# A change to a kernel

A Trainium2 kernel in Tile for eight cores. Each change is traced through the code before it is run; then its result is given, and at the end why.

## The inputs

From the reference program:

~~~python
kernel_name = 'mk_adj_preln_d2_adj_r2_cf1188'
~~~

The reference program's inputs, by name, type and shape, before any split over the cores:

~~~text
x: bfloat16 [2048, 512]
adj: bfloat16 [2048, 2048]
L1_gnn_W: bfloat16 [8, 512, 64]
L1_gnn_a1: bfloat16 [8, 64]
L1_gnn_a2: bfloat16 [8, 64]
L1_gnn_W1: bfloat16 [256, 512]
L1_gnn_b1: bfloat16 [256]
L1_gnn_W2: bfloat16 [128, 256]
L1_gnn_b2: bfloat16 [128]
L1_gnn_W3: bfloat16 [256, 128]
L1_gnn_b3: bfloat16 [256]
L1_gnn_W4: bfloat16 [512, 256]
L1_gnn_b4: bfloat16 [512]
~~~

## The kernel

This version passes the check below.

~~~python
import contextlib
from concourse import mybir
import concourse.bass as bass
BF = mybir.dt.bfloat16
F32 = mybir.dt.float32
ALU = mybir.AluOpType
AF = mybir.ActivationFunctionType
AX = mybir.AxisListType
GROUPS = [list(range(8))]
K1 = 9
P1 = 11
def input_shard_spec():
    return {}
def kernel(tc, ins, outs):
    nc = tc.nc
    V, A, P, T = nc.vector, nc.scalar, nc.gpsimd, nc.tensor
    x, adj = ins["x"], ins["adj"]
    out = outs[0]
    A.preload_act_table_set("natural_log_exp_and_others")
    def gather(dst, src, i):
        inc = cc.remote_dma_broadcast_einops(dst, src, remote_sem=cc.sems[i], repeat="R p f -> S p R f")
        cc.wait_inc(cc.sems[i], inc, acquire=[dst])
    with contextlib.ExitStack() as es:
        sb = es.enter_context(tc.sbuf_pool(name="sb", bufs=1))
        pt = es.enter_context(tc.psum_pool(name="pt", bufs=2))
        pm = es.enter_context(tc.psum_pool(name="pm", bufs=3))
        pa = es.enter_context(tc.psum_pool(name="pa", bufs=2))
        po = es.enter_context(tc.psum_pool(name="po", bufs=1))
        stat = sb.tile([128, 8, 4], F32, name="stat")
        zf = [sb.tile([128, 8, 512], BF, name=f"zf{t}") for t in range(2)]
        dall = sb.tile([128, 8, 32], F32, name="dall")
        wst = [sb.tile([128, 8, 2, 4, 66], BF, name=f"wst{g}") for g in range(2)]
        ust = [sb.tile([128, 8, 4, 66], BF, name=f"ust{g}") for g in range(2)]
        fin = [sb.tile([128, 8, 512], BF, name=f"fin{t}") for t in range(2)]
        cc = es.enter_context(tc.collective(replica_groups=GROUPS, sems=10,
                                            shared_outs=[stat[:], zf[0][:], zf[1][:], dall[:], wst[0][:], wst[1][:],
                                                         ust[0][:], ust[1][:], fin[0][:], fin[1][:]]))
        ET = mybir.EngineType
        es.enter_context(tc.manual_schedule(engines={ET.PE, ET.Activation, ET.DVE, ET.Pool}))
        ident = sb.tile([128, 128], BF, name="ident")
        onesf = sb.tile([128, 128], BF, name="onesf")
        zeros = sb.tile([128, 512], BF, name="zeros")
        P.memset(onesf[:], 1.0)
        P.affine_select(ident[:], onesf[:], pattern=[[-1, 128]], compare_op=ALU.is_equal, fill=0.0,
                        base=0, channel_multiplier=1)
        V.memset(zeros[:], 0.0)
        epst = sb.tile([128, 1], F32, name="epst")
        V.memset(epst[:], 1e-5)
        l0_cm = tc.sbuf_pool(name="l0", bufs=1)
        l0 = l0_cm.__enter__()
        row0 = nc.sync.partition_id() * 256
        arow = l0.tile([128, 2, 2048], BF, name="arow")
        acol = l0.tile([128, 16, 256], BF, name="acol")
        xo = sb.tile([128, 2, 512], BF, name="xo")
        xf = l0.tile([128, 16, 512], BF, name="xf")
        nc.sync.dma_start(out=xo[:], in_=x[bass.ds(row0, 256), :].rearrange("(t p) f -> p t f", p=128))
        for q in range(4):
            nc.sync.dma_start(out=arow[:, :, q * 512:(q + 1) * 512],
                              in_=adj[bass.ds(row0, 256), q * 512:(q + 1) * 512].rearrange("(t p) m -> p t m", p=128))
        for q in range(4):
            nc.sync.dma_start(out=acol[:, q * 4:(q + 1) * 4, :],
                              in_=adj[q * 512:(q + 1) * 512, bass.ds(row0, 256)].rearrange("(k p) n -> p k n", p=128))
        def load_x(q):
            nc.sync.dma_start(out=xf[:, q * 4:(q + 1) * 4, :],
                              in_=x[q * 512:(q + 1) * 512, :].rearrange("(k p) f -> p k f", p=128))
        for q in range(3):
            load_x(q)
        st = sb.tile([128, 2, 6], F32, name="st")
        mv = sb.tile([128, 2, 2], F32, name="mv")
        for t in range(2):
            V.bn_stats(st[:, t, :], xo[:, t, :])
            V.bn_aggr(mv[:, t, :], st[:, t, :])
        vare = sb.tile([128, 2], F32, name="vare")
        nmean = sb.tile([128, 2], F32, name="nmean")
        V.tensor_scalar(vare[:], mv[:, :, 1], 1e-5, None, op0=ALU.add)
        V.tensor_scalar(nmean[:], mv[:, :, 0], -1.0, None, op0=ALU.mult)
        rsum = sb.tile([128, 2, 5], F32, name="rsum")
        V.memset(rsum[:, :, 4:5], 1.0)
        junk = l0.tile([128, 2, 512], BF, name="junk")
        at = sb.tile([128, 16, 256], BF, name="at")
        sp = l0.tile([128, 16, 256], BF, name="sp")
        rs = sb.tile([128, 2], F32, name="rs")
        for q in range(4):
            A.activation(junk[:, 0, :], arow[:, 0, q * 512:(q + 1) * 512], AF.Copy, scale=0.5, accum_out=rsum[:, 0, q:q + 1])
            V.tensor_scalar(junk[:, 1, :], arow[:, 1, q * 512:(q + 1) * 512], 0.5, 0.0, op0=ALU.mult, op1=ALU.add,
                            accum_out=rsum[:, 1, q:q + 1])
            tp = pt.tile([128, 4, 256], BF, name="tp", tag="tp")
            for kk in range(4):
                for t in range(2):
                    k = q * 4 + kk
                    T.transpose(tp[:, kk, t * 128:(t + 1) * 128], arow[:, t, k * 128:(k + 1) * 128], ident[:])
            if q % 2:
                V.tensor_copy(at[:, q * 4:(q + 1) * 4, :], tp[:])
            else:
                A.copy(at[:, q * 4:(q + 1) * 4, :], tp[:])
        V.tensor_reduce(rs[:], rsum[:], axis=AX.X, op=ALU.add)
        degp = pm.tile([128, 2], F32, name="degp", tag="mm")
        T.matmul(degp[:], lhsT=zeros[:, 0:128], rhs=zeros[:, 0:2], start=True, stop=False, skip_group_check=True)
        for q in range(4):
            for k in range(q * 4, q * 4 + 4):
                for t in range(2):
                    T.matmul(degp[:, t:t + 1], lhsT=acol[:, k, t * 128:(t + 1) * 128], rhs=onesf[:, 0:1], start=False,
                             stop=k == 15, skip_group_check=True)
            if q < 3:
                V.tensor_tensor(sp[:, q * 4:(q + 1) * 4, :], at[:, q * 4:(q + 1) * 4, :], acol[:, q * 4:(q + 1) * 4, :], op=ALU.add)
        deg = sb.tile([128, 2], F32, name="deg")
        qq_ = sb.tile([128, 2], F32, name="qq_")
        pay = sb.tile([128, 2, 2], F32, name="pay")
        dinv = sb.tile([128, 2], F32, name="dinv")
        dhal = sb.tile([128, 2], F32, name="dhal")
        V.scalar_tensor_tensor(deg[:], degp[:], 0.5, rs[:], op0=ALU.mult, op1=ALU.add)
        V.scalar_tensor_tensor(qq_[:], deg[:], 1e-30, vare[:], op0=ALU.max, op1=ALU.mult)
        A.activation(dinv[:], vare[:], AF.Ln)
        A.activation(qq_[:], qq_[:], AF.Ln)
        A.activation(qq_[:], qq_[:], AF.Exp, scale=-0.5)
        A.activation(dinv[:], dinv[:], AF.Exp, scale=0.5)
        V.scalar_tensor_tensor(pay[:, :, 0], deg[:], 0.0, qq_[:], op0=ALU.is_gt, op1=ALU.mult)
        V.tensor_mul(pay[:, :, 1], nmean[:], pay[:, :, 0])
        gather(stat[:], pay[:].rearrange("p t c -> p (t c)"), 0)
        V.tensor_copy(xf[:, 12, 0:1], pay[:, 0, 0:1])
        V.tensor_tensor(sp[:, 12:16, :], at[:, 12:16, :], acol[:, 12:16, :], op=ALU.add)
        load_x(3)
        wsb = sb.tile([128, 4, 8, 64], BF, name="wsb")
        ab = sb.tile([128, 2, 512], BF, name="ab")
        w1 = sb.tile([128, 2, 512], BF, name="w1")
        w2 = sb.tile([128, 256], BF, name="w2")
        w3 = sb.tile([128, 2, 128], BF, name="w3")
        w4 = sb.tile([128, 4, 256], BF, name="w4")
        bb = sb.tile([128, 8], BF, name="bb")
        b4 = sb.tile([128, 512], BF, name="b4")
        for tl in (wsb[:, 0, 0, 0:1], wsb[:, 1, 0, 0:1], wsb[:, 2, 0, 0:1], wsb[:, 3, 0, 0:1], ab[:, 0, 0:1], ab[:, 1, 0:1],
                   w1[:, 0, 0:1], w2[:, 0:1], w3[:, 0, 0:1], w4[:, 0, 0:1], bb[:, 0:1], bb[:, 2:3], bb[:, 3:4], b4[:, 0:1]):
            P.tensor_copy(tl, pay[:, 0, 0:1])
        for kt in range(4):
            nc.sync.dma_start(out=wsb[:, kt], in_=ins["L1_gnn_W"][:, kt * 128:(kt + 1) * 128, :].rearrange("h p d -> p h d"))
        nc.sync.dma_start(out=ab[:, 0, :], in_=ins["L1_gnn_a1"][:, :].flatten().partition_broadcast(128))
        nc.sync.dma_start(out=ab[:, 1, :], in_=ins["L1_gnn_a2"][:, :].flatten().partition_broadcast(128))
        nc.sync.dma_start(out=w1[:], in_=ins["L1_gnn_W1"][:, :].rearrange("(t p) f -> p t f", p=128))
        nc.sync.dma_start(out=w2[:], in_=ins["L1_gnn_W2"][:, :])
        nc.sync.dma_start(out=w3[:], in_=ins["L1_gnn_W3"][:, :].rearrange("(t p) f -> p t f", p=128))
        nc.sync.dma_start(out=w4[:], in_=ins["L1_gnn_W4"][:, :].rearrange("(t p) f -> p t f", p=128))
        nc.sync.dma_start(out=bb[:, 0:2], in_=ins["L1_gnn_b1"][:].rearrange("(t p) -> p t", p=128))
        nc.sync.dma_start(out=bb[:, 2:3], in_=ins["L1_gnn_b2"][:].rearrange("(t p) -> p t", p=128))
        nc.sync.dma_start(out=bb[:, 3:5], in_=ins["L1_gnn_b3"][:].rearrange("(t p) -> p t", p=128))
        nc.sync.dma_start(out=b4[:], in_=ins["L1_gnn_b4"][:].partition_broadcast(128))
        go = l0.tile([128, 2, 512], BF, name="go")
        V.tensor_mul(dinv[:], dinv[:], pay[:, :, 0])
        V.tensor_scalar(dhal[:], dinv[:], 0.5, None, op0=ALU.mult)
        for t in range(2):
            V.tensor_scalar(go[:, t, :], xo[:, t, :], pay[:, t, 0:1], pay[:, t, 1:2], op0=ALU.mult, op1=ALU.add)
            V.tensor_scalar(go[:, t, :], go[:, t, :], 0.0, dinv[:, t:t + 1], op0=ALU.max, op1=ALU.mult)
        mask = sb.tile([128, 16, 256], BF, name="mask")
        V.tensor_scalar(mask[:].rearrange("p (t r) n -> p t r n", t=2), at[:].rearrange("p (r t) n -> p t r n", t=2),
                        0.0, None, op0=ALU.is_gt)
        g = l0.tile([128, 16, 512], BF, name="g")
        for k in range(16):
            sc, bi = stat[:, k // 2, (k % 2) * 2:(k % 2) * 2 + 1], stat[:, k // 2, (k % 2) * 2 + 1:(k % 2) * 2 + 2]
            if k in (1, 3, 6, 8, 10, 12, 14):
                A.activation(g[:, k, :], xf[:, k, :], AF.Relu, bias=bi, scale=sc)
            else:
                V.tensor_scalar(g[:, k, :], xf[:, k, :], sc, bi, op0=ALU.mult, op1=ALU.add)
                V.tensor_scalar(g[:, k, :], g[:, k, :], 0.0, None, op0=ALU.max)
        wa = sb.tile([128, 4, 2, 8], BF, name="wa")
        wt = l0.tile([128, 4, 2, 8, 64], BF, name="wt")
        waf = sb.tile([128, 4, 2, 8], F32, name="waf")
        wrep = sb.tile([128, 4, 8, 128], BF, name="wrep")
        def make_wa(i, cs):
            for c in cs:
                V.tensor_tensor(wt[:, c, i], wsb[:, c], ab[:, i, :].rearrange("p (h d) -> p h d", h=8), op=ALU.mult)
                V.tensor_reduce(waf[:, c, i, :], wt[:, c, i], axis=AX.X, op=ALU.add)
        zo = [l0.tile([128, 512], BF, name=f"zo{t}") for t in range(2)]
        zps = [pm.tile([128, 512], F32, name="zp", tag="mm") for t in range(2)]
        for t, k in [(t, k) for k in range(8) for t in range(2)] + [(t, k) for t in range(2) for k in range(8, 16)]:
            T.matmul(zps[t][:], lhsT=sp[:, k, t * 128:(t + 1) * 128], rhs=g[:, k, :], start=k == 0, stop=k == 15)
        for t in range(2):
            V.scalar_tensor_tensor(zo[t][:], zps[t][:], dhal[:, t:t + 1], go[:, t, :], op0=ALU.mult, op1=ALU.add)
            gather(zf[t][:], zo[t][:], 1 + t)
            make_wa(0, (2 * t, 2 * t + 1))
        V.tensor_copy(wa[:, :, 0], waf[:, :, 0])
        P.tensor_copy(wrep[:], wa[:, :, 0, :].unsqueeze(3).to_broadcast([128, 4, 8, 128]))
        make_wa(1, range(4))
        V.tensor_copy(wa[:, :, 1], waf[:, :, 1])
        bf32 = sb.tile([128, 5], F32, name="bf32")
        V.tensor_copy(bf32[:], bb[:, 0:5])
        w1t = sb.tile([128, 4, 256], BF, name="w1t")
        w2t = sb.tile([128, 2, 128], BF, name="w2t")
        w3t = sb.tile([128, 256], BF, name="w3t")
        w4t = sb.tile([128, 2, 512], BF, name="w4t")
        tp = pt.tile([128, 4, 256], BF, name="tp", tag="tp")
        for c in range(4):
            for t in range(2):
                T.transpose(tp[:, c, t * 128:(t + 1) * 128], w1[:, t, c * 128:(c + 1) * 128], ident[:])
        A.copy(w1t[:], tp[:])
        tp = pt.tile([128, 4, 128], BF, name="tp2", tag="tp")
        for c in range(2):
            T.transpose(tp[:, c, :], w2[:, c * 128:(c + 1) * 128], ident[:])
            T.transpose(tp[:, 2 + c, :], w3[:, c, :], ident[:])
        A.copy(w2t[:], tp[:, 0:2, :])
        A.copy(w3t[:], tp[:, 2:4, :].rearrange("p a b -> p (a b)"))
        tp = pt.tile([128, 2, 512], BF, name="tp3", tag="tp")
        for c in range(2):
            for t in range(4):
                T.transpose(tp[:, c, t * 128:(t + 1) * 128], w4[:, t, c * 128:(c + 1) * 128], ident[:])
        A.copy(w4t[:], tp[:])
        st2 = sb.tile([128, 2, 6], F32, name="st2")
        mv2 = sb.tile([128, 2, 2], F32, name="mv2")
        rs2 = sb.tile([128, 2], F32, name="rs2")
        nb2 = sb.tile([128, 2], F32, name="nb2")
        h2 = sb.tile([128, 2, 512], BF, name="h2")
        h2t = sb.tile([128, 4, 256], BF, name="h2t")
        yps = [pm.tile([128, 512], F32, name="yp", tag="mm") for t in range(2)]
        for t in range(2):
            T.matmul(yps[t][:], lhsT=ident[:], rhs=xo[:, t, :], start=True, stop=False)
        for tt in range(2):
            for t in range(2):
                for r in range(8):
                    T.matmul(yps[t][:], lhsT=at[:, r * 2 + tt, t * 128:(t + 1) * 128], rhs=zf[tt][:, r, :],
                             start=False, stop=tt == 1 and r == 7)
        l0_cm.__exit__(None, None, None)
        at_cm = tc.sbuf_pool(name="att", bufs=1)
        ap_ = at_cm.__enter__()
        wk_cm = tc.sbuf_pool(name="wk", bufs=2)
        wk = wk_cm.__enter__()
        x1b = ap_.tile([128, 2, 512], F32, name="x1b")
        hp = [None, None]
        for t in range(2):
            V.bn_stats(st2[:, t, :], yps[t][:])
            V.bn_aggr(mv2[:, t, :], st2[:, t, :])
            A.activation(rs2[:, t:t + 1], mv2[:, t, 1:2], AF.Ln, bias=epst[:, 0:1])
            A.activation(rs2[:, t:t + 1], rs2[:, t:t + 1], AF.Exp, scale=-0.5)
            V.scalar_tensor_tensor(nb2[:, t:t + 1], mv2[:, t, 0:1], -1.0, rs2[:, t:t + 1], op0=ALU.mult, op1=ALU.mult)
            A.activation(h2[:, t, :], yps[t][:], AF.Relu, bias=nb2[:, t:t + 1], scale=rs2[:, t:t + 1])
            hp[t] = pt.tile([128, 4, 128], BF, name="tph", tag="tp")
            for c in range(4):
                T.transpose(hp[t][:, c, :], h2[:, t, c * 128:(c + 1) * 128], ident[:])
        for t in range(2):
            V.tensor_copy(h2t[:, :, t * 128:(t + 1) * 128], hp[t][:])
        dp = pm.tile([128, 2, 16], F32, name="dp", tag="mm")
        for t in range(2):
            for c in range(4):
                T.matmul(dp[:, t, :], lhsT=h2t[:, c, t * 128:(t + 1) * 128], rhs=wa[:, c].rearrange("p a h -> p (a h)"), start=c == 0, stop=c == 3)
        dso = sb.tile([128, 2, 16], F32, name="dso")
        vo = sb.tile([128, 2, 8], F32, name="vo")
        co = sb.tile([128, 8], F32, name="co")
        rb = ap_.tile([128, 8, 256], BF, name="rb")
        c2 = ap_.tile([128, 16, 8, 2], BF, name="c2")
        negc = ap_.tile([128, 16, 8], F32, name="negc")
        who = [ap_.tile([128, 2, 4, 66], BF, name=f"who{g}") for g in range(2)]
        uo = [ap_.tile([128, 4, 66], BF, name=f"uo{g}") for g in range(2)]
        def make_r(j):
            rp = pm.tile([128, 2, 256], F32, name="rp", tag="mm")
            for b in range(2):
                for c in range(4):
                    T.matmul(rp[:, b, :], lhsT=wrep[:, c, 2 * j + b, :], rhs=h2t[:, c, :], start=c == 0, stop=c == 3)
            A.activation(rb[:, 2 * j:2 * j + 2, :], rp[:], AF.Exp, scale=-0.8)
        def make_who(g):
            wp = pm.tile([128, 2, 4, 64], F32, name="wp", tag="mm")
            for t in range(2):
                for c in range(4):
                    T.matmul(wp[:, t].rearrange("p a d -> p (a d)"), lhsT=h2t[:, c, t * 128:(t + 1) * 128],
                             rhs=wsb[:, c, g * 4:g * 4 + 4].rearrange("p h d -> p (h d)"), start=c == 0, stop=c == 3)
            vg = vo[:, :, g * 4:g * 4 + 4].unsqueeze(3)
            V.tensor_tensor(who[g][:, :, :, 0:64], wp[:], vg.to_broadcast([128, 2, 4, 64]), op=ALU.mult)
            gather(wst[g][:].rearrange("p r t h d -> p r (t h d)"), who[g][:].rearrange("p t h d -> p (t h d)"), 4 + g)
            V.tensor_tensor(uo[g][:], who[g][:, 1], co[:, g * 4:g * 4 + 4].unsqueeze(2).to_broadcast([128, 4, 66]), op=ALU.mult)
            gather(ust[g][:].rearrange("p r h d -> p r (h d)"), uo[g][:].rearrange("p h d -> p (h d)"), 6 + g)
        V.tensor_copy(dso[:], dp[:])
        gather(dall[:], dso[:].rearrange("p t h -> p (t h)"), 3)
        V.tensor_scalar(vo[:], dso[:, :, 8:16], 60.0, -60.0, op0=ALU.min, op1=ALU.max)
        A.activation(co[:], dso[:, 1, 8:16], AF.Exp, scale=0.8)
        A.activation(vo[:], vo[:], AF.Exp, scale=0.2)
        for g in range(2):
            V.tensor_copy(who[g][:, :, :, 64:66], vo[:, :, g * 4:g * 4 + 4].unsqueeze(3).to_broadcast([128, 2, 4, 2]))
        make_who(0)
        make_r(0)
        make_who(1)
        for t in range(2):
            V.tensor_tensor(x1b[:, t, :], yps[t][:], b4[:], op=ALU.add)
        make_r(1)
        for t in range(2):
            A.activation(c2[:, t * 8:t * 8 + 8], dall[:, :, t * 16 + 8:t * 16 + 16].unsqueeze(3).to_broadcast([128, 8, 8, 2]), AF.Exp, scale=0.8)
        V.tensor_scalar(negc[:], c2[:, :, :, 0], -1.0, None, op0=ALU.mult)
        enct = ap_.tile([128, 4, 256], BF, name="enct")
        o1p = po.tile([128, 2, 256], F32, name="o1p")
        T.matmul(o1p[:].rearrange("p a n -> p (a n)"), lhsT=zeros[:, 0:128], rhs=zeros[:], start=True, stop=False, skip_group_check=True)
        accs, ens = {}, {}
        def head(h):
            j, b, g, hh = h // 2, h % 2, h // 4, h % 4
            if b == 0:
                accs[j] = pa.tile([128, 2, 2, 65], F32, name="acc")
                T.matmul(accs[j][:].rearrange("p a t d -> p (a t d)"), lhsT=zeros[:, 0:128], rhs=zeros[:, 0:260], start=True, stop=False, skip_group_check=True)
            acc = accs[j]
            xx = wk.tile([128, 16, 256], BF, name="xx")
            qq = wk.tile([128, 16, 256], BF, name="qq", bufs=3)
            four = "p k (n two) -> p k n two"
            V.tensor_tensor(xx[:, 0:K1].rearrange(four, two=2),
                            rb[:, h, :].unsqueeze(1).to_broadcast([128, K1, 256]).rearrange(four, two=2),
                            c2[:, 0:K1, h, :].unsqueeze(2).to_broadcast([128, K1, 128, 2]), op=ALU.max)
            for k in range(15, K1 - 1, -1):
                A.activation(xx[:, k, :], rb[:, h, :], AF.Relu, bias=negc[:, k, h:h + 1])
            for lo, hi in ((12, 16), (P1, 12)):
                P.tensor_tensor(qq[:, lo:hi], xx[:, lo:hi], mask[:, lo:hi], op=ALU.mult)
            V.tensor_tensor(qq[:, 0:K1], xx[:, 0:K1], mask[:, 0:K1], op=ALU.mult)
            if P1 > K1:
                V.tensor_tensor(qq[:, K1:P1], xx[:, K1:P1], mask[:, K1:P1], op=ALU.mult)
            for t in range(2):
                ns = slice(t * 128, (t + 1) * 128)
                for k in range(K1, 16):
                    T.matmul(acc[:, b, t, :], lhsT=mask[:, k, ns], rhs=ust[g][:, k % 8, hh, 0:65],
                             start=False, stop=False, skip_group_check=True)
                for k in range(16):
                    T.matmul(acc[:, b, t, :], lhsT=qq[:, k, ns], rhs=wst[g][:, k % 8, k // 8, hh, 0:65],
                             start=False, stop=k == 15, skip_group_check=True)
        def norm(j):
            acc = accs[j]
            rd = wk.tile([128, 2, 2], F32, name="rd")
            zz = wk.tile([128, 2, 2, 64], F32, name="zz")
            ee = wk.tile([128, 2, 2, 64], F32, name="ee")
            en = wk.tile([128, 2, 2, 64], BF, name="en")
            V.reciprocal(rd[:], acc[:, :, :, 64])
            V.tensor_tensor(zz[:].rearrange("p t a d -> p a t d"), acc[:, :, :, 0:64], rd[:].unsqueeze(3).to_broadcast([128, 2, 2, 64]), op=ALU.mult)
            V.tensor_scalar(ee[:], zz[:], 0.0, None, op0=ALU.min)
            A.activation(ee[:], ee[:], AF.Exp)
            V.scalar_tensor_tensor(en[:], ee[:], -1.0, zz[:], op0=ALU.add, op1=ALU.max)
            tp = pt.tile([128, 256], BF, name="tpe", tag="tp")
            for t in range(2):
                T.transpose(tp[:, t * 128:(t + 1) * 128], en[:, t].rearrange("p a d -> p (a d)"), ident[:])
            A.copy(enct[:, j, :], tp[:])
            for o in range(2):
                T.matmul(o1p[:, o, :], lhsT=w1t[:, j, o * 128:(o + 1) * 128], rhs=enct[:, j, :], start=False, stop=j == 3, skip_group_check=True)
        for h in range(8):
            head(h)
            if h < 2:
                make_r(2 + h)
            if h >= 3 and h % 2:
                norm((h - 3) // 2)
        norm(3)
        o1 = ap_.tile([128, 2, 256], BF, name="o1")
        o2 = ap_.tile([128, 256], BF, name="o2")
        o3 = ap_.tile([128, 2, 256], BF, name="o3")
        A.activation(o1[:, 0, :], o1p[:, 0, :], AF.Relu, bias=bf32[:, 0:1])
        V.tensor_scalar(o1[:, 1, :], o1p[:, 1, :], bf32[:, 1:2], 0.0, op0=ALU.add, op1=ALU.max)
        mp = pm.tile([128, 256], F32, name="mp", tag="mm")
        for c in range(2):
            T.matmul(mp[:], lhsT=w2t[:, c, :], rhs=o1[:, c, :], start=c == 0, stop=c == 1)
        V.tensor_scalar(o2[:], mp[:], bf32[:, 2:3], 0.0, op0=ALU.add, op1=ALU.max)
        for o in range(2):
            mp = pm.tile([128, 256], F32, name="mp", tag="mm")
            T.matmul(mp[:], lhsT=w3t[:, o * 128:(o + 1) * 128], rhs=o2[:], start=True, stop=True)
            if o == 0:
                A.activation(o3[:, o, :], mp[:], AF.Relu, bias=bf32[:, 3 + o:4 + o])
            else:
                V.tensor_scalar(o3[:, o, :], mp[:], bf32[:, 3 + o:4 + o], 0.0, op0=ALU.add, op1=ALU.max)
        fo = [ap_.tile([128, 512], BF, name=f"fo{t}") for t in range(2)]
        for t in range(2):
            mp = pm.tile([128, 512], F32, name="mp4", tag="mm")
            for c in range(2):
                T.matmul(mp[:], lhsT=o3[:, c, t * 128:(t + 1) * 128], rhs=w4t[:, c, :], start=c == 0, stop=c == 1)
            V.tensor_tensor(fo[t][:], mp[:], x1b[:, t, :], op=ALU.add)
            gather(fin[t][:], fo[t][:], 8 + t)
            nc.sync.dma_start(out=out[:, :].rearrange("(r t p) f -> p r t f", p=128, t=2)[:, :, t, :], in_=fin[t][:])
        wk_cm.__exit__(None, None, None)
        at_cm.__exit__(None, None, None)
~~~

## The check

Each version is built for the chip and then run in the instruction-level simulator with its race detector on. The run must end, and the outputs must be finite and agree with the reference within bounds. A version can fail by a data race, a semaphore race, a deadlock, NaN or inf, wrong values, a read of memory that it has not written, or a refusal by the build. The simulator fills memory that was never written with NaN and refuses most reads of bytes that still belong to an earlier tile. Tile gives a tile its slot at its first write; tiles of one tag take their slots in the order in which the code first writes them, while other ready work may be reordered; a deadlock over slots is found when the kernel is built. The race detector takes semaphore waits and drains, with what follows from them, as order. Queue order serves between TensorE's matmuls and transposes, except in the row-tile case below; on another engine it does not order a compute instruction's write after an earlier compute instruction's read, whatever the distance. It also counts as data races, when nothing orders them, two engines on one PSUM bank and 32-partition quadrant, reads included; two matmuls from different row tiles of one tiling mode into one bank and quadrant; and two Pool instructions in which different Q7 cores both read or both write the same 16 partitions, the cores being counted from each operand's start partition. A wait on an engine's compute instruction covers its earlier compute instructions. Most reads of SBUF or PSUM bytes last written under another tensor's name are refused, padding included.

## Change 1, to the kernel above

~~~diff
--- before.py
+++ after.py
@@ -8,7 +8,8 @@
 AX = mybir.AxisListType
 GROUPS = [list(range(8))]
 K1 = 9
-P1 = 11
+P1 = 10
+NWARM = 9
 def input_shard_spec():
     return {}
 def kernel(tc, ins, outs):
@@ -27,13 +28,14 @@
         pa = es.enter_context(tc.psum_pool(name="pa", bufs=2))
         po = es.enter_context(tc.psum_pool(name="po", bufs=1))
         stat = sb.tile([128, 8, 4], F32, name="stat")
-        zf = [sb.tile([128, 8, 512], BF, name=f"zf{t}") for t in range(2)]
+        zf0 = sb.tile([128, 8, 512], BF, name="zf0")
+        zf1 = [sb.tile([128, 8, 256], BF, name=f"zf1{c}") for c in range(2)]
         dall = sb.tile([128, 8, 32], F32, name="dall")
         wst = [sb.tile([128, 8, 2, 4, 66], BF, name=f"wst{g}") for g in range(2)]
         ust = [sb.tile([128, 8, 4, 66], BF, name=f"ust{g}") for g in range(2)]
         fin = [sb.tile([128, 8, 512], BF, name=f"fin{t}") for t in range(2)]
-        cc = es.enter_context(tc.collective(replica_groups=GROUPS, sems=10,
-                                            shared_outs=[stat[:], zf[0][:], zf[1][:], dall[:], wst[0][:], wst[1][:],
+        cc = es.enter_context(tc.collective(replica_groups=GROUPS, sems=11,
+                                            shared_outs=[stat[:], zf0[:], zf1[0][:], zf1[1][:], dall[:], wst[0][:], wst[1][:],
                                                          ust[0][:], ust[1][:], fin[0][:], fin[1][:]]))
         ET = mybir.EngineType
         es.enter_context(tc.manual_schedule(engines={ET.PE, ET.Activation, ET.DVE, ET.Pool}))
@@ -94,6 +96,10 @@
             else:
                 A.copy(at[:, q * 4:(q + 1) * 4, :], tp[:])
         V.tensor_reduce(rs[:], rsum[:], axis=AX.X, op=ALU.add)
+        o1p = po.tile([128, 2, 256], F32, name="o1p")
+        def warm(n):
+            for _ in range(n):
+                T.matmul(o1p[:].rearrange("p a n -> p (a n)"), lhsT=zeros[:, 0:128], rhs=zeros[:], start=True, stop=False, skip_group_check=True)
         degp = pm.tile([128, 2], F32, name="degp", tag="mm")
         T.matmul(degp[:], lhsT=zeros[:, 0:128], rhs=zeros[:, 0:2], start=True, stop=False, skip_group_check=True)
         for q in range(4):
@@ -103,6 +109,7 @@
                              stop=k == 15, skip_group_check=True)
             if q < 3:
                 V.tensor_tensor(sp[:, q * 4:(q + 1) * 4, :], at[:, q * 4:(q + 1) * 4, :], acol[:, q * 4:(q + 1) * 4, :], op=ALU.add)
+        warm(NWARM)
         deg = sb.tile([128, 2], F32, name="deg")
         qq_ = sb.tile([128, 2], F32, name="qq_")
         pay = sb.tile([128, 2, 2], F32, name="pay")
@@ -170,11 +177,15 @@
                 V.tensor_reduce(waf[:, c, i, :], wt[:, c, i], axis=AX.X, op=ALU.add)
         zo = [l0.tile([128, 512], BF, name=f"zo{t}") for t in range(2)]
         zps = [pm.tile([128, 512], F32, name="zp", tag="mm") for t in range(2)]
-        for t, k in [(t, k) for k in range(8) for t in range(2)] + [(t, k) for t in range(2) for k in range(8, 16)]:
+        for t, k in [(t, k) for k in range(6) for t in range(2)] + [(t, k) for t in range(2) for k in range(6, 16)]:
             T.matmul(zps[t][:], lhsT=sp[:, k, t * 128:(t + 1) * 128], rhs=g[:, k, :], start=k == 0, stop=k == 15)
         for t in range(2):
             V.scalar_tensor_tensor(zo[t][:], zps[t][:], dhal[:, t:t + 1], go[:, t, :], op0=ALU.mult, op1=ALU.add)
-            gather(zf[t][:], zo[t][:], 1 + t)
+            if t == 0:
+                gather(zf0[:], zo[0][:], 1)
+            else:
+                for c in range(2):
+                    gather(zf1[c][:], zo[1][:, c * 256:c * 256 + 256], 2 if c == 0 else 10)
             make_wa(0, (2 * t, 2 * t + 1))
         V.tensor_copy(wa[:, :, 0], waf[:, :, 0])
         P.tensor_copy(wrep[:], wa[:, :, 0, :].unsqueeze(3).to_broadcast([128, 4, 8, 128]))
@@ -210,12 +221,16 @@
         h2t = sb.tile([128, 4, 256], BF, name="h2t")
         yps = [pm.tile([128, 512], F32, name="yp", tag="mm") for t in range(2)]
         for t in range(2):
-            T.matmul(yps[t][:], lhsT=ident[:], rhs=xo[:, t, :], start=True, stop=False)
-        for tt in range(2):
+            for r in range(8):
+                T.matmul(yps[t][:], lhsT=at[:, r * 2, t * 128:(t + 1) * 128], rhs=zf0[:, r, :], start=r == 0, stop=False,
+                         skip_group_check=True)
+        for c in range(2):
             for t in range(2):
                 for r in range(8):
-                    T.matmul(yps[t][:], lhsT=at[:, r * 2 + tt, t * 128:(t + 1) * 128], rhs=zf[tt][:, r, :],
-                             start=False, stop=tt == 1 and r == 7)
+                    T.matmul(yps[t][:, c * 256:c * 256 + 256], lhsT=at[:, r * 2 + 1, t * 128:(t + 1) * 128], rhs=zf1[c][:, r, :],
+                             start=False, stop=False, skip_group_check=True)
+                if c == 1:
+                    T.matmul(yps[t][:], lhsT=ident[:], rhs=xo[:, t, :], start=False, stop=True, skip_group_check=True)
         l0_cm.__exit__(None, None, None)
         at_cm = tc.sbuf_pool(name="att", bufs=1)
         ap_ = at_cm.__enter__()
@@ -231,10 +246,15 @@
             V.scalar_tensor_tensor(nb2[:, t:t + 1], mv2[:, t, 0:1], -1.0, rs2[:, t:t + 1], op0=ALU.mult, op1=ALU.mult)
             A.activation(h2[:, t, :], yps[t][:], AF.Relu, bias=nb2[:, t:t + 1], scale=rs2[:, t:t + 1])
             hp[t] = pt.tile([128, 4, 128], BF, name="tph", tag="tp")
+            warm(3)
             for c in range(4):
                 T.transpose(hp[t][:, c, :], h2[:, t, c * 128:(c + 1) * 128], ident[:])
-        for t in range(2):
-            V.tensor_copy(h2t[:, :, t * 128:(t + 1) * 128], hp[t][:])
+            if t == 0:
+                warm(4)
+        V.tensor_copy(h2t[:, :, 0:128], hp[0][:])
+        V.tensor_tensor(x1b[:, 0, :], yps[0][:], b4[:], op=ALU.add)
+        A.copy(h2t[:, :, 128:256], hp[1][:])
+        warm(1)
         dp = pm.tile([128, 2, 16], F32, name="dp", tag="mm")
         for t in range(2):
             for c in range(4):
@@ -252,7 +272,9 @@
             for b in range(2):
                 for c in range(4):
                     T.matmul(rp[:, b, :], lhsT=wrep[:, c, 2 * j + b, :], rhs=h2t[:, c, :], start=c == 0, stop=c == 3)
-            A.activation(rb[:, 2 * j:2 * j + 2, :], rp[:], AF.Exp, scale=-0.8)
+            return rp
+        def exp_r(j):
+            A.activation(rb[:, 2 * j:2 * j + 2, :], rps[j][:], AF.Exp, scale=-0.8)
         def make_who(g):
             wp = pm.tile([128, 2, 4, 64], F32, name="wp", tag="mm")
             for t in range(2):
@@ -267,74 +289,111 @@
         V.tensor_copy(dso[:], dp[:])
         gather(dall[:], dso[:].rearrange("p t h -> p (t h)"), 3)
         V.tensor_scalar(vo[:], dso[:, :, 8:16], 60.0, -60.0, op0=ALU.min, op1=ALU.max)
+        V.tensor_tensor(x1b[:, 1, :], yps[1][:], b4[:], op=ALU.add)
         A.activation(co[:], dso[:, 1, 8:16], AF.Exp, scale=0.8)
         A.activation(vo[:], vo[:], AF.Exp, scale=0.2)
         for g in range(2):
             V.tensor_copy(who[g][:, :, :, 64:66], vo[:, :, g * 4:g * 4 + 4].unsqueeze(3).to_broadcast([128, 2, 4, 2]))
         make_who(0)
-        make_r(0)
+        rps = [make_r(0)]
+        exp_r(0)
+        for t in range(2):
+            A.activation(c2[:, t * 8:t * 8 + 8], dall[:, :, t * 16 + 8:t * 16 + 16].unsqueeze(3).to_broadcast([128, 8, 8, 2]), AF.Exp, scale=0.8)
         make_who(1)
-        for t in range(2):
-            V.tensor_tensor(x1b[:, t, :], yps[t][:], b4[:], op=ALU.add)
-        make_r(1)
-        for t in range(2):
-            A.activation(c2[:, t * 8:t * 8 + 8], dall[:, :, t * 16 + 8:t * 16 + 16].unsqueeze(3).to_broadcast([128, 8, 8, 2]), AF.Exp, scale=0.8)
         V.tensor_scalar(negc[:], c2[:, :, :, 0], -1.0, None, op0=ALU.mult)
+        rps += [make_r(1), make_r(2)]
         enct = ap_.tile([128, 4, 256], BF, name="enct")
-        o1p = po.tile([128, 2, 256], F32, name="o1p")
-        T.matmul(o1p[:].rearrange("p a n -> p (a n)"), lhsT=zeros[:, 0:128], rhs=zeros[:], start=True, stop=False, skip_group_check=True)
         accs, ens = {}, {}
-        def head(h):
+        def head(h, late):
             j, b, g, hh = h // 2, h % 2, h // 4, h % 4
-            if b == 0:
-                accs[j] = pa.tile([128, 2, 2, 65], F32, name="acc")
-                T.matmul(accs[j][:].rearrange("p a t d -> p (a t d)"), lhsT=zeros[:, 0:128], rhs=zeros[:, 0:260], start=True, stop=False, skip_group_check=True)
-            acc = accs[j]
-            xx = wk.tile([128, 16, 256], BF, name="xx")
-            qq = wk.tile([128, 16, 256], BF, name="qq", bufs=3)
             four = "p k (n two) -> p k n two"
-            V.tensor_tensor(xx[:, 0:K1].rearrange(four, two=2),
+            xd = wk.tile([128, K1, 256], BF, name="xd")
+            xa = wk.tile([128, 16 - K1, 256], BF, name="xa", bufs=3)
+            qd = wk.tile([128, K1, 256], BF, name="qd", bufs=3)
+            qa = wk.tile([128, 16 - K1, 256], BF, name="qa", bufs=3)
+            V.tensor_tensor(xd[:].rearrange(four, two=2),
                             rb[:, h, :].unsqueeze(1).to_broadcast([128, K1, 256]).rearrange(four, two=2),
                             c2[:, 0:K1, h, :].unsqueeze(2).to_broadcast([128, K1, 128, 2]), op=ALU.max)
+            late()
+            V.tensor_tensor(qd[:], xd[:], mask[:, 0:K1], op=ALU.mult)
             for k in range(15, K1 - 1, -1):
-                A.activation(xx[:, k, :], rb[:, h, :], AF.Relu, bias=negc[:, k, h:h + 1])
-            for lo, hi in ((12, 16), (P1, 12)):
-                P.tensor_tensor(qq[:, lo:hi], xx[:, lo:hi], mask[:, lo:hi], op=ALU.mult)
-            V.tensor_tensor(qq[:, 0:K1], xx[:, 0:K1], mask[:, 0:K1], op=ALU.mult)
-            if P1 > K1:
-                V.tensor_tensor(qq[:, K1:P1], xx[:, K1:P1], mask[:, K1:P1], op=ALU.mult)
-            for t in range(2):
-                ns = slice(t * 128, (t + 1) * 128)
-                for k in range(K1, 16):
-                    T.matmul(acc[:, b, t, :], lhsT=mask[:, k, ns], rhs=ust[g][:, k % 8, hh, 0:65],
-                             start=False, stop=False, skip_group_check=True)
-                for k in range(16):
-                    T.matmul(acc[:, b, t, :], lhsT=qq[:, k, ns], rhs=wst[g][:, k % 8, k // 8, hh, 0:65],
-                             start=False, stop=k == 15, skip_group_check=True)
-        def norm(j):
+                A.activation(xa[:, k - K1, :], rb[:, h, :], AF.Relu, bias=negc[:, k, h:h + 1])
+            for lo, hi in ((13, 16), (P1, 13)):
+                P.tensor_tensor(qa[:, lo - K1:hi - K1], xa[:, lo - K1:hi - K1], mask[:, lo:hi], op=ALU.mult)
+            def mask_late():
+                if P1 > K1:
+                    V.tensor_tensor(qa[:, 0:P1 - K1], xa[:, 0:P1 - K1], mask[:, K1:P1], op=ALU.mult)
+            def mm():
+                if b == 0:
+                    accs[j] = pa.tile([128, 2, 2, 65], F32, name="acc")
+                    T.matmul(accs[j][:].rearrange("p a t d -> p (a t d)"), lhsT=zeros[:, 0:128], rhs=zeros[:, 0:260], start=True, stop=False, skip_group_check=True)
+                acc = accs[j]
+                for t in range(2):
+                    ns = slice(t * 128, (t + 1) * 128)
+                    for k in range(K1, 16):
+                        T.matmul(acc[:, b, t, :], lhsT=mask[:, k, ns], rhs=ust[g][:, k % 8, hh, 0:65],
+                                 start=False, stop=False, skip_group_check=True)
+                for k in [*range(K1), *range(15, K1 - 1, -1)]:
+                    for t in range(2):
+                        ns = slice(t * 128, (t + 1) * 128)
+                        T.matmul(acc[:, b, t, :], lhsT=qd[:, k, ns] if k < K1 else qa[:, k - K1, ns], rhs=wst[g][:, k % 8, k // 8, hh, 0:65],
+                                 start=False, stop=k == K1, skip_group_check=True)
+            return mask_late, mm
+        zzs, ees, ens, tps = {}, {}, {}, {}
+        def norm_a(j):
             acc = accs[j]
             rd = wk.tile([128, 2, 2], F32, name="rd")
-            zz = wk.tile([128, 2, 2, 64], F32, name="zz")
-            ee = wk.tile([128, 2, 2, 64], F32, name="ee")
-            en = wk.tile([128, 2, 2, 64], BF, name="en")
+            zz = zzs[j] = wk.tile([128, 2, 2, 64], F32, name="zz")
+            ee = ees[j] = wk.tile([128, 2, 2, 64], F32, name="ee")
             V.reciprocal(rd[:], acc[:, :, :, 64])
             V.tensor_tensor(zz[:].rearrange("p t a d -> p a t d"), acc[:, :, :, 0:64], rd[:].unsqueeze(3).to_broadcast([128, 2, 2, 64]), op=ALU.mult)
             V.tensor_scalar(ee[:], zz[:], 0.0, None, op0=ALU.min)
-            A.activation(ee[:], ee[:], AF.Exp)
-            V.scalar_tensor_tensor(en[:], ee[:], -1.0, zz[:], op0=ALU.add, op1=ALU.max)
-            tp = pt.tile([128, 256], BF, name="tpe", tag="tp")
+        def norm_b(j):
+            A.activation(ees[j][:], ees[j][:], AF.Exp)
+        def norm_c(j):
+            en = ens[j] = wk.tile([128, 2, 2, 64], BF, name="en")
+            V.scalar_tensor_tensor(en[:], ees[j][:], -1.0, zzs[j][:], op0=ALU.add, op1=ALU.max)
+        def norm_d(j):
+            tp = tps[j] = pt.tile([128, 256], BF, name="tpe", tag="tp")
             for t in range(2):
-                T.transpose(tp[:, t * 128:(t + 1) * 128], en[:, t].rearrange("p a d -> p (a d)"), ident[:])
-            A.copy(enct[:, j, :], tp[:])
+                T.transpose(tp[:, t * 128:(t + 1) * 128], ens[j][:, t].rearrange("p a d -> p (a d)"), ident[:])
+        def norm_e(j):
+            A.copy(enct[:, j, :], tps[j][:])
+        def norm_f(j):
             for o in range(2):
                 T.matmul(o1p[:, o, :], lhsT=w1t[:, j, o * 128:(o + 1) * 128], rhs=enct[:, j, :], start=False, stop=j == 3, skip_group_check=True)
-        for h in range(8):
-            head(h)
-            if h < 2:
-                make_r(2 + h)
+        def nothing():
+            pass
+        late, mm = head(0, nothing)
+        exp_r(1)
+        for h in range(1, 8):
+            mm_before = mm
+            late, mm = head(h, late)
             if h >= 3 and h % 2:
-                norm((h - 3) // 2)
-        norm(3)
+                norm_a((h - 3) // 2)
+                norm_b((h - 3) // 2)
+            mm_before()
+            if h >= 3 and h % 2:
+                norm_c((h - 3) // 2)
+                norm_d((h - 3) // 2)
+            if h >= 4 and h % 2 == 0:
+                norm_e((h - 4) // 2)
+                norm_f((h - 4) // 2)
+            if h == 1:
+                exp_r(2)
+                rps.append(make_r(3))
+            if h == 2:
+                exp_r(3)
+        late()
+        mm()
+        norm_e(2)
+        norm_f(2)
+        norm_a(3)
+        norm_b(3)
+        norm_c(3)
+        norm_d(3)
+        norm_e(3)
+        norm_f(3)
         o1 = ap_.tile([128, 2, 256], BF, name="o1")
         o2 = ap_.tile([128, 256], BF, name="o2")
         o3 = ap_.tile([128, 2, 256], BF, name="o3")
~~~

### Trace

1. The diff, hunk by hunk.
- `P1` goes from 11 to 10, and `NWARM = 9` is new.
- `zf` becomes `zf0` [128,8,512] and `zf1[0..1]` [128,8,256]. Semaphores go from 10 to 11, and `shared_outs` is updated.
- `o1p` (pool `po`, one bank) is created early. `warm(n)` writes zeros to it with `start=True`, and `warm(NWARM)` follows the degree matmuls.
- The `zps` loop interleaves k<6 instead of k<8. The second gather is split onto semaphores 2 and 10.
- `yps` accumulates zf0, then column halves from zf1, then the identity term last.
- `h2t` is filled half by V, half by A. `x1b` is written earlier. More `warm` calls appear.
- `make_r` returns its PSUM tile; `exp_r` evacuates it later. `c2` moves up.
- `head` uses `xd`, `xa`, `qd`, `qa`, returning `mask_late` and `mm`. `norm` is split into a to f, and the head loop is pipelined by one head.

2. Gathers. `gather(zf1[c][:], zo[1][:, c * 256:c * 256 + 256], 2 if c == 0 else 10)`: the source is [128,256] and the destination [128,8,256], matching `"R p f -> S p R f"`. Semaphore indices in use are 0; 1, 2, 10; 3; 4, 5; 6, 7; 8, 9. That makes eleven distinct values below `sems=11`. Can one wait be met by another's increments? No: each index has one gather. The three z buffers are listed in `shared_outs`, and no local instruction writes them, so an early peer cannot overwrite live local data.

3. `yps` accumulation. For each t, r=0 writes all 512 columns with `start=True`; 512 fp32 is exactly one bank. The has_written bits are then set for every column, and r=1..7 add. For c=0, columns 0:256 receive eight additions with `start=False`; for c=1, columns 256:512 do. Then `lhsT=ident[:], rhs=xo[:, t, :]` adds x across all columns with `stop=True`. Does a half-width write clear the other half? Among matmuls, only one with `start=True` clears the bank's has_written bits, as the Trainium skill's PSUM page says, and there is only one per tile, at the beginning. The terms are the same: even row tiles from zf0 with `r * 2`, odd ones with `r * 2 + 1`.

4. `o1p` and `warm`. The banks remain pt 2 + pm 3 + pa 2 + po 1 = 8. Each warm matmul multiplies zeros, so the result is zero with all bits set. `zeros` is memset near the top, before any call. Could a warm erase a partial sum? The last call is `warm(1)`, before `dp`; the first `norm_f` is in iteration h=4. PE is under `manual_schedule`, so it follows the code's order, and matmuls complete in program order. No engine reads `o1p` before `o1`. The four `norm_f` calls, j=0..3, then add onto zero. This closes.

5. `h2t` and `x1b`. V reads `hp[0]` and A reads `hp[1]`, which are separate slots of `pt` and so separate banks. The two `h2t` halves are disjoint. `V.tensor_tensor(x1b[:, 0, :], yps[0][:], b4[:]...)` reads the bank that `A.activation(h2[:, 0, :], yps[0][:]...)` reads. Can they collide? V's preceding copy of `hp[0]` waits for PE transposes of `h2[:, 0]`, which wait for that activation, so the chain orders them. For t=1, V's `dso` copy waits for `dp`, which reads both halves of `h2t`, behind the t=1 activation. Ordered too. `x1b` now takes its slot in `att`, over old `l0` bytes, at an earlier moment; it must wait only for instructions emitted earlier, including the z gathers already needed by `yps`. No circular wait follows.

6. Tag `mm`, three slots. First-write order: degp, zp0, zp1, yp0, yp1, dp, wp0, rp0, wp1, rp1, rp2, rp3, then mp.
- wp0, rp0 and wp1 need yp0, yp1 and dp released. The last readers are x1b0, the `dso` copy and x1b1 on V, all before `make_who(0)`'s V product.
- rp1 and rp2 need two of wp0, rp0, wp1 released: V evacuates wp0 and wp1, and `exp_r(0)` on A evacuates rp0. All three come earlier in code than `make_r(1)`.
- rp3 needs the third slot, while rp1 and rp2 may still be live; it is emitted after `exp_r(2)` anyway.
Does `exp_r(0)`, or the `c2` activations after it, wait for anything later? `c2` waits for `dall`, sent just after `dso` on every core. The list closes without a cycle.

7. `rb` availability. Heads 0,1 need `exp_r(0)`, before the loop. Heads 2,3 need `exp_r(1)`, after head(0). Heads 4,5 need `exp_r(2)`, emitted at h=1. Heads 6,7 need `exp_r(3)`, emitted at h=2, and `rps.append(make_r(3))` at h=1 makes index 3 valid. Every read follows its write.

8. Head indices. With K1=9, `xd` holds k=0..8 and `xa` holds k=9..15 at positions 0..6. Pool writes qa positions 4:7 (k 13..15) and 1:4 (k 10..12); `mask_late` writes 0:1 (k 9). Together they fill `qa`, and A fills every position of `xa`. In `mm`, k runs 0..8 and then 15 down to 9; `stop=k == K1` falls on the last. `ust` is used only for k=9..15, always the t=1 half that `uo` sends. Pool's operands are SBUF on all 128 partitions, starting at partition 0, so each core stays on its own partitions.

9. The pipeline by hand.
- h=1: V makes xd1, late0, qd1; A makes xa1; Pool makes qa1; then mm0.
- h=3: head(3), with late2 inside it; `norm_a(0)` reads accs[0], finished by mm0 (h=1) and mm1 (h=2); `norm_b(0)`; mm2, creating accs[1]; `norm_c(0)`, `norm_d(0)`.
- h=4: mm3, then `norm_e(0)`, `norm_f(0)`.
- h=5: `norm_a(1)` after mm2 and mm3; mm4 creates accs[2] in accs[0]'s slot, released by `norm_a(0)` at h=3.
- h=7: `norm_a(2)` after mm5 at h=6; mm6 takes accs[1]'s slot, released at h=5.
- Tail: late7, mm7, e/f for 2, then a to f for 3.
No norm precedes its heads.

10. Slots in `wk`. qd3 and qa3 need qd0 and qa0 released by mm0, emitted at h=1, two iterations earlier. xa3 needs Pool's reads of head 0 and late0 at h=1. xd2 needs qd0's V read. Could V block on itself through PE? At h=3 `norm_a(0)` needs mm1, which needs late1, already issued on V at h=2. `norm_c(0)` needs `norm_b(0)`, behind head(3)'s activations, which need only earlier releases. At h=7 the same holds four heads on. No wait points forward. For `tp`, tpe1 and tpe2 follow copies of earlier ones, so two slots suffice.

11. Space. The four head tags use 2·4608 + 3·3584 + 3·4608 + 3·3584 = 44,544 bytes against 40,960 before. The growth is 3.5 KiB. The printed `sb` tiles are near 110 KiB, `att` about 19 KiB and `wk` about 49 KiB, together under 180 KiB against some 208 usable.

12. Remaining operands. `warm` streams 512 columns into one bank. `norm_a` reads an acc bank whose PE writes are finished, while mm2 writes the other slot. `zps` keeps `start=k == 0` and `stop=k == 15` per t, and each k appears once. `make_who` and its gathers are unchanged.

13. Weighing. No fault was found. The riskiest new access is the early `x1b` read of `yps` next to A's read of the same bank, closed by the `hp[0]` copy and by the `dso` copy. Next is `warm` overwriting `o1p`, closed by the last `warm(1)` standing before `dp`. What remains is the unseen collective machinery with an eleventh semaphore. The forecast is that the version passes.

Verdict before the run: it passes the check (chance of passing: 84 in 100).

### Result

The version passed the check.

## Why change 1 passed

A near version read memory that it had not written, or went out of bounds:

~~~text
concourse.bass_interp.WorkerFailure: Worker process crashed during simulation: 1 (exit code 1), 3 (exit code 1), 4 (exit code 1), 7 (exit code 1), 8 (exit code 1)
Worker 1 raised RuntimeError: Attempt to read data for sbuf tensor qa_653 (id: 82) accessed memory that's potentially conflicting with
- g_330 (line 162, id: 49)
(The other workers' errors are in this exception's `raised`, and on stderr.)
~~~

From that version to this one:

~~~diff
--- before.py
+++ after.py
@@ -307,8 +307,4 @@
         def head(h, late):
             j, b, g, hh = h // 2, h % 2, h // 4, h % 4
-            if b == 0:
-                accs[j] = pa.tile([128, 2, 2, 65], F32, name="acc")
-                T.matmul(accs[j][:].rearrange("p a t d -> p (a t d)"), lhsT=zeros[:, 0:128], rhs=zeros[:, 0:260], start=True, stop=False, skip_group_check=True)
-            acc = accs[j]
             four = "p k (n two) -> p k n two"
             xd = wk.tile([128, K1, 256], BF, name="xd")
@@ -329,4 +325,8 @@
                     V.tensor_tensor(qa[:, 0:P1 - K1], xa[:, 0:P1 - K1], mask[:, K1:P1], op=ALU.mult)
             def mm():
+                if b == 0:
+                    accs[j] = pa.tile([128, 2, 2, 65], F32, name="acc")
+                    T.matmul(accs[j][:].rearrange("p a t d -> p (a t d)"), lhsT=zeros[:, 0:128], rhs=zeros[:, 0:260], start=True, stop=False, skip_group_check=True)
+                acc = accs[j]
                 for t in range(2):
                     ns = slice(t * 128, (t + 1) * 128)
@@ -365,27 +365,26 @@
         def nothing():
             pass
-        late = nothing
-        for h in range(8):
+        late, mm = head(0, nothing)
+        exp_r(1)
+        for h in range(1, 8):
+            mm_before = mm
             late, mm = head(h, late)
-            j = (h - 3) // 2
             if h >= 3 and h % 2:
-                norm_a(j)
-                norm_b(j)
-            mm()
+                norm_a((h - 3) // 2)
+                norm_b((h - 3) // 2)
+            mm_before()
             if h >= 3 and h % 2:
-                norm_c(j)
-                norm_d(j)
+                norm_c((h - 3) // 2)
+                norm_d((h - 3) // 2)
             if h >= 4 and h % 2 == 0:
                 norm_e((h - 4) // 2)
                 norm_f((h - 4) // 2)
-            if h < 2:
-                if h == 0:
-                    exp_r(1)
-                else:
-                    exp_r(2)
-                    rps.append(make_r(3))
+            if h == 1:
+                exp_r(2)
+                rps.append(make_r(3))
             if h == 2:
                 exp_r(3)
         late()
+        mm()
         norm_e(2)
         norm_f(2)
~~~

The easiest place to break is slice k=9, position 0 of `qa`. Pool writes positions 1 to 6; position 0 is written only by `mask_late`, which runs inside the following `head` call at `late()`. The matmuls for k=9 read it through `qa[:, k - K1, ns]`.

The passing loop saves `mm_before = mm`, calls `head(h, late)`, which emits the previous head's `mask_late`, and only then calls `mm_before()`. So late0 comes before mm0 at h=1, late6 before mm6 at h=7, and in the tail `late()` stands before `mm()`.

The near version called `mm()` in the same trip as its own `head(h, late)`, with at most `norm_a` and `norm_b` between them. Its `late` came one trip later, and for h=7 after the loop, so every `mm` was traced before the write of `qa` position 0. The code decides this: a dependency goes to writes already emitted, so a later write cannot feed the read.

The message fits: a read of `qa_653` met bytes of `g_330`, the `g` tile of the closed `l0` pool. It names neither the reading instruction nor the slice, but the code does: only the matmuls in `mm` read `qa`, and position 0 is the only part of it that was not written before them. The refusal rule for another tile's bytes is the check's. On a chip the same order would presumably multiply stale bytes (not run).

The trace in hindsight. The forecast was right. Steps 8 to 10 decided it: step 8 gives position 0 to `mask_late`, step 9 places late0 before mm0, and step 10 says mm1 "needs late1, already issued on V at h=2". Step 13 ranked the `x1b` read as riskiest and did not name this order. The pass settles for the build and the simulator the doubts about the bank order in step 5, the `mm` slots in step 6 and the eleventh semaphore in step 13; it is no run on the chip.

To carry over. When part of a tile's write is deferred into a closure called in a later loop trip, check for the first trip, a middle trip and the tail that it is emitted before the code that reads that part.
